# A change to a kernel

A Trainium2 kernel in raw Bass. Each change is traced through the code before it is run; then its result is given, and at the end why.

## The inputs

The reference program's inputs, by name, type and shape:

~~~text
L0_attn_x: float32 [16, 512, 256]
L0_attn_W_in: float32 [1024, 256]
L0_attn_A_log: float32 [512, 16]
L0_attn_W_B: float32 [16, 512]
L0_attn_W_C: float32 [16, 512]
L0_attn_W_dt: float32 [512, 512]
L0_attn_b_dt: float32 [512]
L0_attn_D: float32 [512]
L0_attn_output_gate: float32 [1]
L0_attn_W_out: float32 [256, 512]
L0_ffn_wqkv: float32 [2, 256, 1536]
L0_ffn_q_scale: float32 [2, 64]
L0_ffn_k_scale: float32 [2, 64]
L0_ffn_wo: float32 [2, 512, 256]
L0_ffn_ln_g: float32 [2, 256]
L0_ffn_ln_b: float32 [2, 256]
L0_ffn_w1: float32 [2, 256, 1364]
L0_ffn_b1: float32 [2, 1364]
L0_ffn_w2: float32 [2, 682, 256]
L0_ffn_b2: float32 [2, 256]
L0_c: float32 [16, 256]
L0_wmod: float32 [256, 1536]
~~~

## The kernel

This version passes the check below. Parts that the changes do not touch are left out, as marked.

~~~python
from contextlib import ExitStack
import numpy as np
import concourse.bass as bass
import concourse.mybir as mybir
from concourse.alu_op_type import AluOpType as ALU
ACT = mybir.ActivationFunctionType
F32 = mybir.dt.float32
BF16 = mybir.dt.bfloat16
I32 = mybir.dt.int32
F32R = mybir.dt.float32r
AX_X = mybir.AxisListType.X
P = 128
BATCH, SEQ, DIM = 16, 512, 256
CHUNKS = DIM // P
TILES = SEQ // P
# ... lines 16 to 23 left out
DEPTH, HEADS, DIM_HEAD, WINDOW = 2, 8, 64, 128
INNER = HEADS * DIM_HEAD
PAIRS = HEADS // 2
HID = int(DIM * 4 * 2 / 3)
HID_CHUNKS = -(-HID // P)
# ... lines 29 to 40 left out
    def __init__(self, sem, per_pass, unit=1):
        self.sem, self.per_pass, self.unit = sem, per_pass * unit, unit
    def at(self, done, k=0):
        return done * self.per_pass + (k * self.unit + 1)
# ... lines 45 to 50 left out
class Banks:
    def __init__(self, tiles, full, uses):
        self.tiles, self.full = tiles, full
        self.where, self.count, self.before, last = {}, [0] * len(tiles), {}, {}
        for name, bank, signal, k in uses:
# ... lines 56 to 63 left out
    def tile(self, name):
        return self.tiles[self.where[name][0]]
    def wait_free(self, eng, done, name):
        signal, k = self.before[name]
        if not (isinstance(done, int) and done == 0 and k < 0):
            eng.wait_ge(signal.sem, signal.at(done, k))
    def wait_full(self, eng, done, name):
        bank, k = self.where[name]
        eng.wait_ge(self.full[bank], done * self.count[bank] + k + 1)
    def filled(self, instruction, name):
        instruction.then_inc(self.full[self.where[name][0]], 1)
def host_constants():
    eye = np.eye(P, dtype=np.float32)
    mean = np.full((P, P), 1.0 / DIM, np.float32)
# ... lines 78 to 137 left out
        self.slot = dict(zip(uses, places))
# ... lines 139 to 143 left out
class WorkBanks:
# ... lines 145 to 147 left out
    def wait_free(self, eng, s, name):
        at = next(n for n, use in enumerate(self.uses) if use[0] == name)
        turn = s - self.uses[at][2]
        until = {}
        for bank in self.uses[at][1]:
            for back in (0, -1, -2):
                held = self.uses[:at] if back == 0 else self.uses
                found = [use for use in held if bank in use[1] and self.happens(turn + back + use[2])]
                if found:
                    _, _, lead, signal, k = found[-1]
                    until[signal] = max(until.get(signal, (back + lead, k)), (back + lead, k))
                    break
        for signal, (back, k) in until.items():
            eng.wait_ge(signal.sem, signal.at(turn + back, k))
# ... lines 162 to 164 left out
def mixer_pass(nc, inp, mod, x1_dram, stack_dram, bc_dram):
    with ExitStack() as ctx:
        def sb(name, shape, dt=F32):
            return ctx.enter_context(nc.sbuf_tensor("a_" + name, shape, dt))
# ... lines 169 to 171 left out
        def signal(name, per_pass, unit=1):
            signals.append(Signal(sem(name), per_pass, unit))
            return signals[-1]
# ... lines 175 to 179 left out
        ident = sb("ident", [P, P])
# ... lines 181 to 199 left out
        xn = sb("xn", [P, TILES, DIM])
# ... lines 201 to 293 left out
        uses, turn = [], 0
# ... lines 295 to 310 left out
        def load_wait(eng, s, ring, loaded, k):
            i = ring.slot[k]
            wait(eng, loaded[i], s, sum(ring.slot[n] == i for n in ring.slot if n <= k))
        def pipeline(eng, steps):
            def one_pass(i, parity, leads):
                for name, lead, *at in MIXER_SCHEDULE:
                    if lead in leads and name in steps:
                        steps[name](i + lead, (parity + lead) % 2, *at)
            one_pass(-1, 1, (1,))
            one_pass(0, 0, (0, 1))
            with eng.Fori(0, BATCH // 2 - 1) as j:
                one_pass(2 * j + 1, 1, (-1, 0, 1))
                one_pass(2 * j + 2, 0, (-1, 0, 1))
            one_pass(BATCH - 1, 1, (-1, 0))
            one_pass(BATCH, 0, (-1,))
# ... lines 326 to 370 left out
        def _(pe):
# ... lines 372 to 440 left out
            def project_out(s, slot, m):
# ... lines 442 to 456 left out
        def _(act):
# ... lines 458 to 460 left out
            def copy_input(s, slot, c):
                wait(act, x1_done, s - 2, CHUNKS)
                wait(act, x_turned, s, c + 1)
                nc.scalar.activation(x_t[slot][:, c, :], bank(f"xT{c}"), ACT.Copy).then_inc(x_t_done.sem, 1)
            def statistics(s, slot, _):
                wait(act, h_turned, s - 1, CHUNKS)
                wait(act, x_loaded, s, 1)
                for t in range(TILES):
                    nc.scalar.activation(xn[:, t, :], xt[:, t, :], ACT.Copy, accum_out=neg_mean[:, t:t + 1]).then_inc(total_done.sem, 1)
                wait(act, total_done, s, TILES)
                nc.scalar.activation(neg_mean[:], neg_mean[:], ACT.Copy, scale=-1.0 / DIM).then_inc(mean_done.sem, 1)
# ... lines 472 to 491 left out
            def cut_upper(s, slot, c):
                wait(act, z_full, s - 1, INNER_CHUNKS)
                wait(act, h_done, s, c + 1)
                nc.scalar.activation(h_upper[:, c, :].bitcast(F32R), bank(f"hT{c}"), ACT.Copy).then_inc(h_upper_done.sem, 1)
            def copy_x(s, slot, m):
                wait(act, skip_begun, s - 2, 2)
                wait(act, xs_full, s, m + 1)
                nc.scalar.activation(xs[slot][:, m, :], bank(f"xs{m}"), ACT.Copy).then_inc(xs_done.sem, 1)
            def copy_z(s, slot, m):
                wait(act, gated_done, s - 2, INNER_CHUNKS)
                wait(act, z_full, s, m + 1)
                nc.scalar.activation(sz[slot][:, m, :], bank(f"z{m}"), ACT.Copy).then_inc(z_done.sem, 1)
# ... lines 504 to 507 left out
            def copy_bc(s, slot, _):
                wait(act, bc_stored, s - 1, 1)
                wait(act, bc_full, s, 1)
                nc.scalar.activation(bc[:], bank("bc0")[0:2 * STATES, :], ACT.Copy).then_inc(bc_done.sem, 1)
            def upper_bc(s, slot, _):
                wait(act, input_vec, s - 2, len(by_vector))
                wait(act, bc_full, s, 1)
                nc.scalar.activation(bc_parts[slot][0:32, :], bank("bc0")[0:2 * STATES, :], ACT.Copy).then_inc(parts_upper.sem, 1)
            def middle_bc(s, slot, _):
                wait(act, parts_done, s - 1, 1)
                wait(act, parts_rest, s, 1)
                nc.scalar.activation(bc_mid[:], bank("bc0")[0:2 * STATES, :], ACT.Copy).then_inc(parts_mid.sem, 1)
                nc.scalar.activation(bc_parts[slot][32:64, :], bank("bc0")[0:2 * STATES, :], ACT.Copy).then_inc(parts_mid.sem, 1)
# ... lines 521 to 567 left out
        def _(dve):
# ... lines 569 to 582 left out
            def step_size(s, slot, half):
# ... lines 584 to 586 left out
                nc.vector.tensor_tensor(sp_p[:], sp_p[:], work[:], ALU.mult).then_inc(series_done.sem, 1)
                step(1)
                nc.vector.scalar_tensor_tensor(sp_p[:], sp_p[:], -0.5, work[:], ALU.add, ALU.mult).then_inc(series_done.sem, 1)
                step(2)
                nc.vector.scalar_tensor_tensor(work[:], sp_p[:], 1.0, work[:], ALU.add, ALU.mult).then_inc(series_done.sem, 1)
# ... lines 592 to 594 left out
            def scan_input(s, slot, q):
# ... lines 596 to 600 left out
                nc.vector.tensor_tensor(slots[q % 2][:], u[slot][:, d, :].unsqueeze(1).to_broadcast([P, GROUP, SEQ]),
                                        slots[q % 2][:], ALU.mult).then_inc(input_vec.sem, 1)
            def scan(s, slot, q):
# ... lines 604 to 614 left out
                nc.vector.tensor_tensor_scan(flat(h), flat(factor), flat(term), 0.0, ALU.mult, ALU.add).then_inc(scan_done.sem, 1)
            def gate(s, slot, d):
                wait(dve, sum_done, s, 2 * GROUPS * (d // 2) + 2 * GROUPS - 1 + d % 2)
                wait(dve, silu_done, s, 1)
                nc.vector.tensor_tensor(yv[slot][:, d, :], y_sum[d % 2][:], sz[slot][:, d, :], ALU.mult).then_inc(gated_done.sem, 1)
            def residual(s, slot, m):
                wait(dve, x1_stored, s - 1, 1)
                wait(dve, out_full, s, m + 1)
                nc.vector.scalar_tensor_tensor(x1_t[:, m, :], bank(f"out{m}"), mod[:, 2 * MOD_GATE_A + m, bass.ds(s, 1)],
                                               x_t[slot][:, m, :], ALU.mult, ALU.add).then_inc(x1_done.sem, 1)
# ... lines 625 to 638 left out
        def _(pool):
            def add_parts(s, slot, half):
                pair = slice(2 * half, 2 * half + 2)
                wait(pool, log_chosen, s, half + 1)
                nc.gpsimd.tensor_tensor(dt[slot][:, pair, :], dt[slot][:, pair, :], sp_ln[:], ALU.add).then_inc(dt_sum.sem, 1)
                wait(pool, dt_sum, s, half + 1)
                wait(pool, xs_done, s, INNER_CHUNKS)
                nc.gpsimd.tensor_tensor(u[slot][:, pair, :], dt[slot][:, pair, :], xs[slot][:, pair, :], ALU.mult)\
                    .then_inc(u_done.sem, 1)
                wait(pool, u_done, s, half + 1)
                nc.gpsimd.tensor_tensor(dt[slot][:, pair, 0:1], half_cut[:], half_cut[:], ALU.add).then_inc(dt_done.sem, 1)
            def scan_input(s, slot, q):
# ... lines 651 to 657 left out
                nc.gpsimd.tensor_tensor(state[state_ring.slot[q]][:], u[slot][:, d, :].unsqueeze(1).to_broadcast([P, GROUP, SEQ]),
                                        b_wide[b_ring.slot[k]][:], ALU.mult).then_inc(input_pool.sem, 1)
            def times_c(s, slot, q):
                load_wait(pool, s, c_ring, c_loaded, q // 2)
                wait(pool, scan_done, s, q + 1)
                h = state[state_ring.slot[q]]
# ... lines 664 to 684 stand in the diff
    SEQS = DEPTH * BATCH
    with ExitStack() as ctx:
        def sb(name, shape, dt=F32):
            return ctx.enter_context(nc.sbuf_tensor("b_" + name, shape, dt))
# ... lines 689 to 691 left out
        def signal(name, per_pass, unit=1):
            signals.append(Signal(sem(name), per_pass, unit))
            return signals[-1]
# ... lines 695 to 697 left out
        ident, mean_mat = (squares[:, i, :] for i in range(2))
        mask = squares[:, 2:4, :].rearrange("p a b -> p (a b)")
        w_qkv = [sb(f"w_qkv{i}", [P, CHUNKS, 3 * INNER]) for i in range(2)]
        w_o = sb("w_o", [P, PAIRS, DIM])
        w_1 = [sb(f"w_1{i}", [P, CHUNKS, W_1_COLS]) for i in range(2)]
        w_2 = sb("w_2", [P, HID_CHUNKS, DIM])
        rotary = [sb(f"rotary{l}", [P, TILES, 2, 2, DIM_HEAD]) for l in range(DEPTH)]
        ln_g = sb("ln_g", [P, SEQS, CHUNKS])
        ln_b = sb("ln_b", [P, SEQS, CHUNKS])
        b_1a = sb("b_1a", [P, SEQS, HID_CHUNKS])
        b_1g = sb("b_1g", [P, SEQS, HID_CHUNKS])
# ... lines 709 to 714 stand in the diff
        hx_upper, hx_lower = (sb(f"hx_part{i}", [P, CHUNKS, SEQ]) for i in range(2))
        qk_rate = sb("qk_rate", [P, 2, HEADS])
        qk = sb("qk", [P, 2, INNER])
        by_cos = sb("by_cos", [P, 2, INNER])
        qk_rot = sb("qk_rot", [P, 2, INNER])
        qk_sq = qk_rot
        q_t = sb("q_t", [P, PAIRS, SEQ])
        k_t = sb("k_t", [P, PAIRS, SEQ])
        v = [sb(f"v{i}", [P, TILES, INNER]) for i in range(2)]
        scores = [sb(f"scores{i}", [P, HEADS, 2 * WINDOW]) for i in range(2)]
        probs_t = [sb(f"probs_t{i}", [P, 2 * HEADS, WINDOW]) for i in range(2)]
        row_max = sb("row_max", [P, TILES, HEADS])
# ... lines 727 to 733 stand in the diff
        xc = sb("xc", [P, CHUNKS, SEQ])
        rstd = sb("rstd", [P, SEQ])
        x2_sum = rstd
        hn = xc
        hn_upper, hn_lower = (sb(f"hn_part{i}", [P, CHUNKS, SEQ]) for i in range(2))
        gelu = [sb(f"gelu{i}", [P, SEQ]) for i in range(2)]
        h2 = sb("h2", [P, HID_CHUNKS, SEQ])
        sq = h2[:, 0:CHUNKS, :]
        x1_t = gelu
        tokens = h2[:, CHUNKS:2 * CHUNKS, :]
# ... lines 744 to 748 left out
        def by_head(x):
            return x[:].rearrange("p x (h d) -> p x h d", d=DIM_HEAD)
        def for_heads(table, width):
            return table.unsqueeze(2).to_broadcast([P, 2, HEADS, width])
        def tokens_of(x):
            return x.rearrange("p c s -> p (c s)").rearrange("p (t d) -> p t d", d=DIM)
        def hid_rows(m):
            return min(P, HID - m * P)
# ... lines 757 to 768 left out
        k_t_done = signal("k_t_done", TILES)
        v_done = signal("v_done", TILES)
        masked_done = signal("masked_done", TILES * PAIRS)
# ... lines 772 to 778 stand in the diff
        on_dve = [x for n, x in enumerate(turn_uses) if n % 2 == 1]
        probs_t_act = signal("probs_t_act", len(on_act))
        probs_t_dve = signal("probs_t_dve", len(on_dve))
        x_res_loaded = signal("x_res_loaded", 1, 16)
        x2_done = signal("x2_done", CHUNKS)
# ... lines 784 to 792 left out
        gelu_done = signal("gelu_done", HID_CHUNKS)
        h2_done = signal("h2_done", HID_CHUNKS)
# ... lines 795 to 808 left out
        def use_next(stage, name, reader, k):
            uses.append((name, next_bank[stage], reader, k))
            next_bank[stage] ^= 1
        for name, k, *i in SCHEDULE:
            if name in ("pq", "pk"):
                use_next(1, f"{name[1]}{k}", qk_done, 2 * k + (1 if name == "pq" else 2))
            elif name == "ptr":
                use_next(1, f"q_t{k}", q_t_done, k + 1)
                use_next(1, f"k_t{k}", k_t_done, k + 1)
            elif name == "v":
                use_next(1, f"v{k}", v_done, k + 1)
            elif name == "wo":
                use_next(3, f"wo{k}", x2_done, k + 1)
            elif name == "mean":
                use_next(3, "mean", xc_done, CHUNKS)
            elif name == "var":
                use_next(3, "var", ln_done, 1)
            elif name == "ga":
                use_next(3, f"g{k}", gelu_done if k < HID // P else h2_done, k + 1)
                if k < HID // P:
                    use_next(3, f"a{k}", h2_done, k + 1)
            elif name == "wd":
                use_next(3, f"wd{k}", x_out_done, k + 1)
            elif name == "score":
                g = i[0]
# ... lines 834 to 843 stand in the diff
        def keys_of(w):
            return (0, 2 * WINDOW) if w else (WINDOW, 2 * WINDOW)
        def pipeline(eng, steps):
            def one_pass(i, parity, stages, layers):
                for name, *at in SCHEDULE:
                    stage, lead = STAGE[name], LEAD[STAGE[name]]
                    if name in FIRST_LAYER + LAST_LAYER and stage in stages and layers[stage] != (name in LAST_LAYER):
                        continue
                    if stage in stages and name in steps:
                        of = [layers[stage]] if stage in layers else []
                        steps[name](i + lead, (parity + lead) % 2, *of, *at)
            def passes(first, end, layers):
                with eng.Fori(first // 2, end // 2) as j:
                    one_pass(2 * j + 1, 1, (1, 2, 3), layers)
                    one_pass(2 * j + 2, 0, (1, 2, 3), layers)
            one_pass(-1, 1, (1,), {1: 0})
            one_pass(0, 0, (1, 2), {1: 0})
            passes(1, BATCH - 1, {1: 0, 3: 0})
            one_pass(BATCH - 1, 1, (1, 2, 3), {1: 1, 3: 0})
            one_pass(BATCH, 0, (1, 2, 3), {1: 1, 3: 0})
            passes(BATCH + 1, SEQS - 1, {1: 1, 3: 1})
            one_pass(SEQS - 1, 1, (2, 3), {3: 1})
            one_pass(SEQS, 0, (3,), {3: 1})
        with nc.Block() as block:
            @block.vector
            def _(dve):
                nc.vector.memset(eps_bias[:], LN_EPS)
                nc.vector.memset(norm_bias[:], 0.5 * float(np.log(SCREEN)))
# ... lines 872 to 877 stand in the diff
        def _(sp):
            def load_qkv():
                for i, done in enumerate(qkv_loaded):
                    at = slice(i * INNER, (i + 1) * INNER)
# ... lines 882 to 888 left out
            def load_w_2(l):
                whole = HID // P
                sp.dma_start(w_2[:, 0:whole, :], inp["L0_ffn_w2"][l, 0:whole * P].rearrange("(c p) f -> p c f", p=P))\
                    .then_inc(w_2_loaded, 16)
                sp.dma_start(w_2[0:HID - whole * P, whole, :], inp["L0_ffn_w2"][l, whole * P:HID]).then_inc(w_2_loaded, 16)
# ... lines 894 to 904 left out
            def load_res(s, slot, _):
                sp.wait_ge(x2_done.sem, x2_done.at(s))
# ... lines 907 to 909 left out
            def store(s, slot, layer, _):
# ... lines 911 to 917 left out
            def load_x1(s, slot, layer, _):
                sp.wait_ge(h2_done.sem, h2_done.at(s, HID_CHUNKS))
# ... lines 920 to 928 left out
        def _(pe):
# ... lines 930 to 966 left out
            def score(s, slot, w, g):
# ... lines 968 to 971 left out
                first = w * WINDOW - (WINDOW - lo)
                for h in range(2):
                    psum.wait_free(pe, s, f"s{w}_{g}_{h}")
                for n in range(2):
                    for h in range(2):
                        at, p = slice(h * DIM_HEAD, (h + 1) * DIM_HEAD), 2 * g + n
                        last = nc.tensor.matmul(s_banks[h][:, n * 2 * WINDOW + lo:n * 2 * WINDOW + hi],
                                                q_t[at, p, w * WINDOW:(w + 1) * WINDOW],
                                                k_t[at, p, first:first + hi - lo], start=True, stop=True)
                        if n:
                            psum.filled(last, f"s{w}_{g}_{h}")
            def turn_probs(s, slot, w, i):
                name, blocks = f"pt{w}_{i}", blocks_of(w, i)
                psum.wait_free(pe, s, name)
                pe.wait_ge(probs_done.sem, probs_done.at(s, PAIRS * w + blocks[-1][0] // 2 + 1))
                for n, (h, blk) in enumerate(blocks):
                    last = nc.tensor.transpose(psum.tile(name)[:, n * P:(n + 1) * P],
                                               scores[w % 2][:, h, blk * WINDOW:(blk + 1) * WINDOW], ident)
                psum.filled(last, name)
            def attend(s, slot, w):
                by_act, by_dve = probs_t_until(w)
                pe.wait_ge(probs_t_act.sem, probs_t_act.at(s, by_act))
                pe.wait_ge(probs_t_dve.sem, probs_t_dve.at(s, by_dve))
# ... lines 995 to 1013 stand in the diff
                if m == 0:
                    pe.wait_ge(o_t_done.sem, o_t_done.at(s, TILES))
                    pe.wait_ge(w_o_loaded, 16 * (layer + 1))
                product(s, f"wo{m}", w_o, m * P, [o_t[:, p, :] for p in range(PAIRS)])
            def mean(s, slot, layer, _):
                pe.wait_ge(x2_added.sem, x2_added.at(s, 1))
                psum.wait_free(pe, s, "mean")
                psum.filled(nc.tensor.matmul(psum.tile("mean")[:], mean_mat, x2_sum[:], start=True, stop=True), "mean")
            def var(s, slot, layer, _):
                pe.wait_ge(sq_added.sem, sq_added.at(s, 1))
                psum.wait_free(pe, s, "var")
                psum.filled(nc.tensor.matmul(psum.tile("var")[:], mean_mat, sq[:, 0, :], start=True, stop=True), "var")
            def gate_and_value(s, slot, layer, m):
# ... lines 1027 to 1031 left out
                for stem, at in ((("g", whole + m), ("a", m)) if m < whole else (("g", 2 * whole),)):
# ... lines 1033 to 1039 left out
                    psum.filled(last, f"{stem}{m}")
            def project_down(s, slot, layer, m):
                psum.wait_free(pe, s, f"wd{m}")
                if m == 0:
# ... lines 1044 to 1051 stand in the diff
                for t in range(2):
                    for c in range(CHUNKS):
                        at, tile = t * DIM + c * P, 2 * i + t
# ... lines 1055 to 1061 stand in the diff
            def square_qk(s, slot, layer, w):
                act.wait_ge(qk_sum_done.sem, qk_sum_done.at(s, w))
                for i, stem in enumerate("qk"):
                    psum.wait_full(act, s, f"{stem}{w}")
# ... lines 1066 to 1071 left out
            def copy_q(s, slot, layer, w):
                if not (isinstance(s, int) and s == 0):
                    act.wait_ge(masked_done.sem, masked_done.at(s - 1, PAIRS * (w + 1)))
                psum.wait_full(act, s, f"q_t{w}")
                nc.scalar.activation(q_t[:, :, w * P:(w + 1) * P],
                                     psum.tile(f"q_t{w}")[:].rearrange("p (n c) -> p n c", c=P), ACT.Copy).then_inc(q_t_done.sem, 1)
            def values(s, slot, layer, t):
                psum.wait_full(act, s, f"v{t}")
                nc.scalar.activation(v[slot][:, t, :], psum.tile(f"v{t}")[:], ACT.Copy).then_inc(v_done.sem, 1)
            def exponentials(s, slot, w):
                lo, hi = keys_of(w)
                act.wait_ge(row_bias_done.sem, row_bias_done.at(s, w + 1))
                for h in range(HEADS):
                    e = nc.scalar.activation(scores[w % 2][:, h, lo:hi], scores[w % 2][:, h, lo:hi], ACT.Exp,
                                             bias=row_bias[:, w, h:h + 1], accum_out=row_sum[:, w, h:h + 1])
                    if h % 2:
                        e.then_inc(probs_done.sem, 1)
            def copy_turned(s, slot, w, i):
# ... lines 1090 to 1104 stand in the diff
                nc.scalar.activation(sq, xc[:], ACT.Square).then_inc(sq_done.sem, 1)
            def deviation(s, slot, layer, _):
                act.wait_ge(xn_done.sem, xn_done.at(s))
                psum.wait_full(act, s, "var")
                nc.scalar.activation(rstd[:], psum.tile("var")[:], ACT.Ln, bias=eps_bias[:]).then_inc(ln_done.sem, 1)
                act.wait_ge(ln_done.sem, ln_done.at(s, 1))
                nc.scalar.activation(rstd[:], rstd[:], ACT.Exp, scale=-0.5).then_inc(rstd_done.sem, 1)
            def affine(s, slot, layer, _):
                act.wait_ge(h2_done.sem, h2_done.at(s))
                act.wait_ge(xn_done.sem, xn_done.at(s, 1))
                for c in range(CHUNKS):
                    nc.scalar.activation(hn[:, c, :], xc[:, c, :], ACT.Identity, scale=ln_g[:, bass.ds(s, 1), c],
                                         bias=ln_b[:, bass.ds(s, 1), c]).then_inc(hn_done.sem, 1)
            def gate(s, slot, layer, m):
                rows = hid_rows(m)
# ... lines 1120 to 1124 left out
                nc.scalar.activation(gelu[m % 2][0:rows, :], psum.tile(f"g{m}")[at:at + rows, :], ACT.Gelu,
                                     bias=b_1g[at:at + rows, bass.ds(s, 1), m]).then_inc(gelu_done.sem, 1)
                if m == HID_CHUNKS - 1:
                    nc.scalar.preload_act_table_set(EXP_AND_LN)
            def copy_tokens(s, slot, layer, i):
                act.wait_ge(turned[i].sem, turned[i].at(s - BATCH, 1))
                nc.scalar.activation(tokens_of(tokens)[:, 2 * i:2 * i + 2, :],
# ... lines 1132 to 1138 stand in the diff
                pool.wait_ge(qk_rot_done.sem, qk_rot_done.at(s, w))
# ... lines 1140 to 1146 stand in the diff
                x = x[:, :, 0:SEQ]
                nc.vector.tensor_copy(upper[:].bitcast(F32R), x).then_inc(signal.sem, 1)
                dve.wait_ge(signal.sem, signal.at(s, 1))
# ... lines 1150 to 1153 left out
            def cut_hn(s, slot, layer, _):
                dve.wait_ge(hn_done.sem, hn_done.at(s, CHUNKS))
                cut_parts(s, hn, hn_upper, hn_lower, hn_cut)
            def sum_squares(s, slot, layer, w):
                dve.wait_ge(qk_sq_done.sem, qk_sq_done.at(s, 2 * w + 2))
                nc.vector.tensor_reduce(qk_rate[:].rearrange("p x h -> p (x h)"),
                                        qk_sq[:].rearrange("p x (h d) -> p (x h) d", d=DIM_HEAD), AX_X, ALU.add)\
# ... lines 1161 to 1163 left out
            def normalise_qk(s, slot, layer, w):
                dve.wait_ge(by_cos_done.sem, by_cos_done.at(s, w))
                dve.wait_ge(qk_rate_done.sem, qk_rate_done.at(s, w + 1))
                for i, stem in enumerate("qk"):
                    psum.wait_full(dve, s, f"{stem}{w}")
                    nc.vector.tensor_tensor(qk[:, i, :].rearrange("p (h d) -> p h d", d=DIM_HEAD),
                                            psum.tile(f"{stem}{w}")[:].rearrange("p (h d) -> p h d", d=DIM_HEAD),
                                            qk_rate[:, i, :].unsqueeze(2).to_broadcast([P, HEADS, DIM_HEAD]),
                                            ALU.mult).then_inc(qk_done.sem, 1)
            def times_sin(s, slot, layer, w):
                half = DIM_HEAD // 2
                dve.wait_ge(qk_done.sem, qk_done.at(s, 2 * w + 2))
                for i in range(2):
                    to, source = slice(i * half, (i + 1) * half), slice((1 - i) * half, (2 - i) * half)
                    nc.vector.tensor_tensor(by_head(qk_rot)[:, :, :, to], by_head(qk)[:, :, :, source],
                                            for_heads(rotary[layer][:, w, 1, :, to], half), ALU.mult).then_inc(by_sin_done.sem, 1)
            def add_rotated(s, slot, layer, w):
                dve.wait_ge(by_cos_done.sem, by_cos_done.at(s, w + 1))
                dve.wait_ge(by_sin_done.sem, by_sin_done.at(s, 2 * w + 2))
                nc.vector.tensor_tensor(qk_rot[:], qk_rot[:], by_cos[:], ALU.add).then_inc(qk_rot_done.sem, 1)
            def copy_k(s, slot, layer, w):
                if not (isinstance(s, int) and s == 0):
                    dve.wait_ge(masked_done.sem, masked_done.at(s - 1, PAIRS * min(w + 2, TILES)))
# ... lines 1187 to 1189 left out
            def mask_scores(s, slot, w, g):
# ... lines 1191 to 1195 left out
                for h in range(2):
# ... lines 1197 to 1199 left out
                    for n in range(2):
                        at, head = n * 2 * WINDOW, 2 * (2 * g + n) + h
                        last = nc.vector.tensor_tensor_reduce(
                            out=scores[w % 2][:, head, lo:hi], in0=s_banks[h][:, at + lo:at + hi], in1=mask[:, lo:hi],
                            scale=1.0, scalar=MASKED, op0=ALU.add, op1=ALU.max, accum_out=row_max[:, w, head:head + 1])
                    last.then_inc(masked_done.sem, 1)
                if g == 1:
                    dve.wait_ge(masked_done.sem, masked_done.at(s, PAIRS * (w + 1)))
                    nc.vector.tensor_scalar(row_bias[:, w, :], row_max[:, w, :], -1.0, None, ALU.mult).then_inc(row_bias_done.sem, 1)
            def copy_turned(s, slot, w, i):
                if (w, i) in on_dve:
# ... lines 1211 to 1226 stand in the diff
                nc.vector.tensor_tensor(plain(x2, c), psum.tile(f"wo{c}")[:], x_res[:, c, :], ALU.add).then_inc(x2_done.sem, 1)
                if c == CHUNKS - 1:
                    dve.wait_ge(x2_done.sem, x2_done.at(s, CHUNKS))
                    dve.wait_ge(xn_done.sem, xn_done.at(s))
                    nc.vector.tensor_tensor(x2_sum[:], shifted(x2, 0), shifted(x2, 1), ALU.add).then_inc(x2_added.sem, 1)
            def add_squares(s, slot, layer, _):
                dve.wait_ge(sq_done.sem, sq_done.at(s, 1))
                nc.vector.tensor_tensor(sq[:, 0, :], sq[:, 0, :], sq[:, 1, :], ALU.add).then_inc(sq_added.sem, 1)
            def centre(s, slot, layer, _):
                dve.wait_ge(x2_done.sem, x2_done.at(s, CHUNKS))
# ... lines 1237 to 1239 left out
                psum.wait_full(dve, s, "mean")
                for c in range(CHUNKS):
                    nc.vector.tensor_tensor(xc[:, c, :], shifted(x2, c), psum.tile("mean")[:], ALU.subtract).then_inc(xc_done.sem, 1)
            def normalise_tokens(s, slot, layer, _):
                dve.wait_ge(rstd_done.sem, rstd_done.at(s, 1))
                dve.wait_ge(sq_done.sem, sq_done.at(s, 1))
                nc.vector.tensor_tensor(xc[:], xc[:], rstd[:].unsqueeze(1).to_broadcast([P, CHUNKS, SEQ]),
                                        ALU.mult).then_inc(xn_done.sem, 1)
            def gated(s, slot, layer, m):
                rows = hid_rows(m)
# ... lines 1250 to 1254 left out
                nc.vector.scalar_tensor_tensor(h2[0:rows, m, :], psum.tile(name)[0:rows, :], b_1a[0:rows, bass.ds(s, 1), m],
                                               gelu[m % 2][0:rows, :], ALU.add, ALU.mult).then_inc(h2_done.sem, 1)
            def finish(s, slot, layer, c):
                psum.wait_full(dve, s, f"wd{c}")
                nc.vector.scalar_tensor_tensor(x_out[:, c, :], psum.tile(f"wd{c}")[:], b_2[:, bass.ds(s, 1), c],
                                               plain(x2, c), ALU.add, ALU.add).then_inc(x_out_done.sem, 1)
            def add_x1(s, slot, layer, c):
                b = s - BATCH
                dve.wait_ge(x1_loaded.sem, x1_loaded.at(b, CHUNKS))
                dve.wait_ge(x_out_done.sem, x_out_done.at(s, c + 1))
# ... lines 1265 to 1271 stand in the diff
        loaded, b_1_loaded = ctx.enter_context(nc.semaphore("v_loaded")), ctx.enter_context(nc.semaphore("v_b_1_loaded"))
        small = [ctx.enter_context(nc.sbuf_tensor(f"v_small{i}", [P, DEPTH, x.shape[2]], F32))
                 for i, x in enumerate((ln_g, ln_b, b_2, b_1a, b_1g))]
        g, b, b2, b1a, b1g = small
        tables = ctx.enter_context(nc.sbuf_tensor("v_tables", [P, TILES, 2, 2, DIM_HEAD], F32))
        scales = ctx.enter_context(nc.sbuf_tensor("v_scales", [P, DEPTH, 2, 2, DIM_HEAD], F32))
        half, whole, rest = DIM_HEAD // 2, HID // P, HID % P
        next_qkv = [ctx.enter_context(nc.sbuf_tensor(f"v_next_qkv{i}", [P, CHUNKS, 3 * INNER], F32)) for i in range(2)]
        next_w_1 = [ctx.enter_context(nc.sbuf_tensor(f"v_next_w_1{i}", [P, CHUNKS, W_1_COLS], F32)) for i in range(2)]
        wholes = [ctx.enter_context(nc.sbuf_tensor(f"v_whole{i}", [P, CHUNKS, cols], F32))
                  for i, cols in enumerate((3 * INNER, W_1_COLS, W_1_COLS, 3 * INNER))]
# ... lines 1283 to 1355 left out
def setup_weights(nc, inp, banks, ident, mean_mat, pick, picks, w_in_t, w_dt_t, w_bc_t, w_out_t,
                  neg_a, b_dt, skip_d, mod, ln_eps):
    with ExitStack() as ctx:
        def sb(name, shape, dt=F32):
            return ctx.enter_context(nc.sbuf_tensor("s_" + name, shape, dt))
# ... lines 1361 to 1370 left out
        gate = sb("gate", [P, 1])
# ... lines 1372 to 1391 left out
        with nc.Block() as block:
            @block.sync
            def _(sp):
                sp.dma_start(ident[:], inp["c_squares"][:, 0:P]).then_inc(squares_loaded, 16)
# ... lines 1396 to 1404 left out
            def _(act):
                act.dma_start(pick[:], inp["c_pick"]).then_inc(small_loaded, 16)
                act.dma_start(a_log[:], inp["L0_attn_A_log"].rearrange("(c p) n -> p c n", p=P)).then_inc(small_loaded, 16)
                with nc.allow_non_contiguous_dma(reason="three short vectors"):
                    act.dma_start(b_dt[:], inp["L0_attn_b_dt"].rearrange("(c p) -> p c", p=P)).then_inc(small_loaded, 16)
                    act.dma_start(skip_d[:], inp["L0_attn_D"].rearrange("(c p) -> p c", p=P)).then_inc(small_loaded, 16)
                    act.dma_start(gate[:], inp["L0_attn_output_gate"].rearrange("(a b) -> a b", a=1)
                                  .to_broadcast([P, 1])).then_inc(small_loaded, 16)
# ... lines 1413 to 1415 left out
                nc.scalar.activation(gate[:], gate[:], ACT.Sigmoid).then_inc(gate_step, 1)
# ... lines 1417 to 1440 left out
            def _(dve):
# ... lines 1442 to 1463 left out
                for i, g in enumerate((MOD_GATE_A, MOD_GATE_B)):
                    part, at = mod[:, 2 * g:2 * g + 2, :], slice(2 * i, 2 * i + 2)
                    nc.vector.tensor_scalar(sign[:, at], part, 0.0, 2.0, ALU.is_ge, ALU.mult).then_inc(mod_step, 1)
                    nc.vector.scalar_tensor_tensor(size[:, at], part, -1.0, part, ALU.mult, ALU.max).then_inc(mod_step, 1)
# ... lines 1468 to 1499 left out
~~~

## The check

Each version is built for the chip and then run in the instruction-level simulator with its race detector on. The run must end, and the outputs must be finite and agree with the reference within bounds. A version can fail by a data race, a semaphore race, a deadlock, NaN or inf, wrong values, a read of memory that it has not written, or a refusal by the build. The simulator fills memory that was never written with NaN and refuses most reads of bytes that still belong to an earlier tile.

## Change 1, to the kernel above

~~~diff
--- before.py
+++ after.py
@@ -664,21 +664,21 @@
                 nc.gpsimd.tensor_tensor(h[:], h[:], c_wide[c_ring.slot[q // 2]][:], ALU.mult).then_inc(cmul_done.sem, 1)
             pipeline(pool, {"dtadd": add_parts, "mul": scan_input, "cmul": times_c})
 STEPS = {1: "hxload hxs pq pk psq pss prate pnorm prot padd ptr ptc v vc",
-         2: "resload score mask exp pt att onorm ot otc",
+         2: "resload score mask exp rate rx rt rtc pt att onorm",
          3: "wo add mean cen sq sqs var dev xn hn hns ga gelu gated wd fin store sum turn turnc x1load outstore"}
 STAGE = {step: stage for stage, steps in STEPS.items() for step in steps.split()}
 FIRST_LAYER, LAST_LAYER = ("store",), ("sum", "turn", "turnc", "x1load", "outstore")
 LEAD = {1: 1, 2: 0, 3: -1}
 ORDER = """
-mask:0.0 exp:0 score:0.0 add:0 mask:0.1 hxs:0 add:1 mask:1.0 cen:0 mask:1.1 wo:0 score:0.1 psq:0 sq:0 wo:1 score:1.0
-pq:0 pss:0 hxload:0 sqs:0 mean:0 score:1.1 pnorm:0 pk:0 prate:0 pt:0.0 pt:0.1 score:2.0 exp:1 mask:2.0 resload:0
-prot:0 var:0 v:0 padd:0 pt:1.0 vc:0 onorm:0 att:0 score:2.1 ptc:0 dev:0 mask:2.1 pt:1.1 ptr:0 psq:1 pq:1 x1load:0 pk:1
-pt:1.2 pss:1 pt:1.3 prate:1 score:3.0 pnorm:1 ot:0 att:1 mask:3.0 prot:1 exp:2 padd:1 xn:0 otc:0 vc:1 v:1 ptc:1
-score:3.1 onorm:1 hns:0 hn:0 pt:2.0 outstore:0 ptr:1 mask:3.1 pq:2 pk:2 psq:2 pss:2 gated:0 pt:2.1 pt:2.2 ga:0 ga:1
-gated:1 gelu:0 prate:2 pnorm:2 pt:2.3 ot:1 prot:2 gelu:1 padd:2 gated:2 onorm:2 exp:3 vc:2 gelu:2 otc:1 ga:2 gated:3
-v:2 att:2 ga:3 gelu:3 store:0 gated:4 gelu:4 pt:3.0 ptc:2 ptr:2 pt:3.1 psq:3 ga:4 gelu:5 pss:3 gated:5 ga:5 prate:3
-fin:0 pq:3 pk:3 pt:3.2 wd:0 turnc:0 pt:3.3 pnorm:3 wd:1 prot:3 att:3 turnc:1 sum:0 turn:0 fin:1 turn:1 ot:2 ptr:3
-sum:1 padd:3 onorm:3 ptc:3 otc:2 otc:3 ot:3 v:3 vc:3
+hxload:0 score:0.0 exp:0 psq:0 hxs:0 mask:0.0 wo:0 wo:1 add:0 score:0.1 add:1 resload:0 mask:0.1 pq:0 sq:0 cen:0
+prate:0 mask:1.0 mean:0 score:1.0 pss:0 pk:0 pt:0.0 pt:0.1 score:1.1 sqs:0 mask:1.1 pnorm:0 var:0 dev:0 rate:0 rx:0
+rt:0 rtc:0 att:0 exp:1 v:0 score:2.0 vc:0 prot:0 onorm:0 padd:0 ptr:0 xn:0 ptc:0 pq:1 pk:1 psq:1 mask:2.0 hn:0 pss:1
+pt:1.0 pt:1.1 score:2.1 prate:1 pt:1.2 mask:2.1 pnorm:1 pt:1.3 mask:3.0 prot:1 exp:2 vc:1 padd:1 score:3.0 v:1 rate:1
+rx:1 rt:1 rtc:1 att:1 onorm:1 ptr:1 ptc:1 pss:2 pq:2 pk:2 psq:2 pt:2.0 prate:2 pt:2.1 mask:3.1 score:3.1 pt:2.2
+pnorm:2 exp:3 pt:2.3 prot:2 v:2 padd:2 vc:2 ptc:2 hns:0 rate:2 rx:2 rt:2 rtc:2 att:2 onorm:2 pss:3 ptr:2 pq:3 pk:3
+ga:0 psq:3 prate:3 gated:0 gelu:0 pt:3.0 pt:3.1 pnorm:3 gated:1 gelu:1 ga:1 prot:3 pt:3.2 gelu:2 pt:3.3 v:3 ga:2
+rate:3 rx:3 rt:3 rtc:3 att:3 gated:2 vc:3 gelu:3 gelu:4 ptr:3 padd:3 gated:3 onorm:3 ga:3 gated:4 ga:4 ptc:3 gated:5
+x1load:0 fin:0 gelu:5 sum:0 ga:5 wd:0 wd:1 turnc:0 turn:0 fin:1 store:0 sum:1 turn:1 turnc:1 outstore:0
 """
 SCHEDULE = steps_of(ORDER)
 def stack_pass(nc, inp, mod, x1_dram, stack_dram, parts_dram, out):
@@ -709,6 +709,7 @@
         b_2 = sb("b_2", [P, SEQS, CHUNKS])
         load_stack_weights(nc, inp, squares, rotary, ln_g, ln_b, b_1a, b_1g, b_2, w_qkv, w_1, parts_dram)
         eps_bias = sb("eps_bias", [P, 1])
+        one = sb("one", [P, 1])
         norm_bias = sb("norm_bias", [P, 1])
         waiter = sb("waiter", [P, TILES * PAIRS])
         hx = sb("hx", [P, CHUNKS, SEQ + 1])
@@ -727,7 +728,8 @@
         row_bias = sb("row_bias", [P, TILES, HEADS])
         row_sum = sb("row_sum", [P, TILES, HEADS])
         row_rate = sb("row_rate", [P, TILES, HEADS])
-        o = [sb(f"o{i}", [P, INNER]) for i in range(2)]
+        rate_t = sb("rate_t", [P, PAIRS, WINDOW])
+        rate_wide = sb("rate_wide", [P, HEADS, DIM_HEAD])
         o_t = sb("o_t", [P, PAIRS, SEQ])
         x_res = sb("x_res", [P, CHUNKS, SEQ])
         x2 = sb("x2", [P, CHUNKS, SEQ + 1])
@@ -772,7 +774,8 @@
         row_bias_done = signal("row_bias_done", TILES)
         probs_done = signal("probs_done", TILES * PAIRS)
         row_rate_done = signal("row_rate_done", TILES)
-        o_done = signal("o_done", TILES)
+        rate_wide_done = signal("rate_wide_done", TILES)
+        rate_t_done = signal("rate_t_done", TILES)
         o_t_done = signal("o_t_done", TILES)
         turn_uses = [(w, i) for w in range(TILES) for i in range(4 if w else 2)]
         on_act = [x for n, x in enumerate(turn_uses) if n % 2 == 0]
@@ -834,10 +837,10 @@
                 uses += [(f"s{k}_{g}_{h}", 4 + h, masked_done, PAIRS * k + 2 * g + h + 1) for h in range(2)]
             elif name == "pt":
                 use_next(2, f"pt{k}_{i[0]}", *probs_t_signal(k, i[0]))
-            elif name == "ot":
-                use_next(2, f"ot{k}", o_t_done, k + 1)
+            elif name == "rt":
+                use_next(2, f"r{k}", rate_t_done, k + 1)
             elif name == "att":
-                use_next(2, f"o{k}", o_done, k + 1)
+                use_next(2, f"o{k}", o_t_done, k + 1)
         psum = Banks(banks_all, [sem(f"full{i}") for i in range(8)], uses)
         def blocks_of(w, i):
             return [(2 * i + h, blk) for h in range(2) for blk in range(2)] if w else [(4 * i + h, 1) for h in range(4)]
@@ -872,6 +875,9 @@
                 nc.vector.memset(hx[:, 1, 0:1], 0.0)
                 nc.vector.memset(x2[:, 1, 0:1], 0.0)
                 nc.vector.memset(row_sum[:], 0.0)
+                nc.vector.memset(w_2[:, HID_CHUNKS - 1, :], 0.0)
+                nc.vector.memset(h2[:, HID_CHUNKS - 1, :], 0.0)
+                nc.vector.memset(one[:], 1.0)
         start_signals(nc, signals)
         block = ctx.enter_context(nc.Block())
         @block.sync
@@ -995,19 +1001,22 @@
                 if w == 0:
                     pe.wait_ge(v_done.sem, v_done.at(s, TILES))
                 psum.wait_free(pe, s, f"o{w}")
-                for h in range(HEADS):
-                    blocks = (0, 1) if w else (1,)
+                blocks = (0, 1) if w else (1,)
+                for p in range(PAIRS):
                     for blk in blocks:
-                        last = nc.tensor.matmul(psum.tile(f"o{w}")[:, h * DIM_HEAD:(h + 1) * DIM_HEAD], probs_t[w % 2][:, 2 * h + blk, :],
-                                                v[slot][:, w - 1 + blk, h * DIM_HEAD:(h + 1) * DIM_HEAD],
-                                                start=(blk == blocks[0]), stop=(blk == 1))
+                        for h in range(2):
+                            at = (2 * p + h) * DIM_HEAD
+                            last = nc.tensor.matmul(psum.tile(f"o{w}")[h * DIM_HEAD:(h + 1) * DIM_HEAD, p * WINDOW:(p + 1) * WINDOW],
+                                                    v[slot][:, w - 1 + blk, at:at + DIM_HEAD], probs_t[w % 2][:, 2 * (2 * p + h) + blk, :],
+                                                    start=(blk == blocks[0]), stop=(blk == 1))
                 psum.filled(last, f"o{w}")
-            def turn_output(s, slot, w):
-                pe.wait_ge(o_done.sem, o_done.at(s, w + 1))
-                psum.wait_free(pe, s, f"ot{w}")
+            def turn_rate(s, slot, w):
+                pe.wait_ge(rate_wide_done.sem, rate_wide_done.at(s, w + 1))
+                psum.wait_free(pe, s, f"r{w}")
                 for p in range(PAIRS):
-                    last = nc.tensor.transpose(psum.tile(f"ot{w}")[:, p * P:(p + 1) * P], o[w % 2][:, p * P:(p + 1) * P], ident)
-                psum.filled(last, f"ot{w}")
+                    last = nc.tensor.transpose(psum.tile(f"r{w}")[:, p * WINDOW:(p + 1) * WINDOW],
+                                               rate_wide[:, 2 * p:2 * p + 2, :].rearrange("p h d -> p (h d)"), ident)
+                psum.filled(last, f"r{w}")
             def project_out(s, slot, layer, m):
                 if m == 0 and layer == DEPTH - 1:
                     pe.wait_ge(tokens_done.sem, tokens_done.at(s - BATCH))
@@ -1044,8 +1053,7 @@
                     pe.wait_ge(w_2_loaded, 16 * 2 * (layer + 1))
                 for k in range(HID_CHUNKS):
                     pe.wait_ge(h2_done.sem, h2_done.at(s, k + 1))
-                    last = nc.tensor.matmul(psum.tile(f"wd{m}")[:], w_2[0:hid_rows(k), k, m * P:(m + 1) * P],
-                                            h2[0:hid_rows(k), k, :], start=(k == 0), stop=(k == HID_CHUNKS - 1))
+                    last = nc.tensor.matmul(psum.tile(f"wd{m}")[:], w_2[:, k, m * P:(m + 1) * P], h2[:, k, :], start=(k == 0), stop=(k == HID_CHUNKS - 1))
                 psum.filled(last, f"wd{m}")
             def turn_sum(s, slot, layer, i):
                 pe.wait_ge(y_done.sem, y_done.at(s - BATCH, CHUNKS))
@@ -1055,7 +1063,7 @@
                         last = nc.tensor.transpose(psum.tile(f"wd{i}")[:, at:at + P], x_out[:, c, tile * P:(tile + 1) * P], ident)
                 last.then_inc(turned[i].sem, 1)
             pipeline(pe, {"pq": project_q, "pk": project_k, "ptr": turn_qk, "v": values, "score": score, "pt": turn_probs,
-                          "att": attend, "ot": turn_output, "wo": project_out, "mean": mean, "var": var,
+                          "att": attend, "rt": turn_rate, "wo": project_out, "mean": mean, "var": var,
                           "ga": gate_and_value, "wd": project_down, "turn": turn_sum})
         @block.scalar
         def _(act):
@@ -1090,15 +1098,15 @@
                 if (w, i) in on_act:
                     name = f"pt{w}_{i}"
                     psum.wait_full(act, s, name)
-                    act.wait_ge(o_done.sem, o_done.at(s, max(w - 1, 0)))
+                    act.wait_ge(o_t_done.sem, o_t_done.at(s, max(w - 1, 0)))
                     to = probs_t[w % 2][:, 4 * i:4 * i + 4, :] if w else probs_t[0][:, 8 * i + 1:8 * i + 8:2, :]
                     nc.scalar.activation(to, psum.tile(name)[:].rearrange("p (n c) -> p n c", c=P), ACT.Copy)\
                         .then_inc(probs_t_act.sem, 1)
-            def copy_output(s, slot, w):
-                psum.wait_full(act, s, f"ot{w}")
-                act.wait_ge(x2_done.sem, x2_done.at(s))
-                nc.scalar.activation(o_t[:, :, w * WINDOW:(w + 1) * WINDOW],
-                                     psum.tile(f"ot{w}")[:].rearrange("p (n c) -> p n c", c=P), ACT.Copy).then_inc(o_t_done.sem, 1)
+            def copy_rate(s, slot, w):
+                act.wait_ge(o_t_done.sem, o_t_done.at(s, w))
+                psum.wait_full(act, s, f"r{w}")
+                nc.scalar.activation(rate_t[:], psum.tile(f"r{w}")[:].rearrange("p (n c) -> p n c", c=WINDOW), ACT.Copy)\
+                    .then_inc(rate_t_done.sem, 1)
             def square(s, slot, layer, _):
                 act.wait_ge(x_out_done.sem, x_out_done.at(s))
                 act.wait_ge(xc_done.sem, xc_done.at(s, CHUNKS))
@@ -1132,7 +1140,7 @@
                                      psum.tile(f"wd{i}")[:].rearrange("p (t d) -> p t d", d=DIM), ACT.Copy).then_inc(tokens_done.sem, 1)
             nc.scalar.preload_act_table_set(EXP_AND_LN)
             pipeline(act, {"psq": square_qk, "prate": rate_qk, "ptc": copy_q, "vc": values, "exp": exponentials, "pt": copy_turned,
-                           "otc": copy_output, "sq": square, "dev": deviation, "hn": affine, "gelu": gate, "turnc": copy_tokens})
+                           "rtc": copy_rate, "sq": square, "dev": deviation, "hn": affine, "gelu": gate, "turnc": copy_tokens})
         @block.gpsimd
         def _(pool):
             def times_cos(s, slot, layer, w):
@@ -1140,7 +1148,13 @@
                 pool.wait_ge(qk_done.sem, qk_done.at(s, 2 * w + 2))
                 nc.gpsimd.tensor_tensor(by_head(by_cos), by_head(qk), for_heads(rotary[layer][:, w, 0], DIM_HEAD), ALU.mult)\
                     .then_inc(by_cos_done.sem, 1)
-            pipeline(pool, {"prot": times_cos})
+            def widen_rate(s, slot, w):
+                pool.wait_ge(row_rate_done.sem, row_rate_done.at(s, w + 1))
+                pool.wait_ge(rate_t_done.sem, rate_t_done.at(s, w))
+                nc.gpsimd.tensor_tensor(rate_wide[:], row_rate[:, w, :].unsqueeze(2).to_broadcast([P, HEADS, DIM_HEAD]),
+                                        one[:].unsqueeze(2).to_broadcast([P, HEADS, DIM_HEAD]), ALU.mult)\
+                    .then_inc(rate_wide_done.sem, 1)
+            pipeline(pool, {"prot": times_cos, "rx": widen_rate})
         @block.vector
         def _(dve):
             def cut_parts(s, x, upper, lower, signal):
@@ -1211,16 +1225,16 @@
                     psum.wait_full(dve, s, f"pt{w}_{i}")
                     to = probs_t[w % 2][:, 4 * i:4 * i + 4, :] if w else probs_t[0][:, 8 * i + 1:8 * i + 8:2, :]
                     nc.vector.tensor_copy(to, psum.tile(f"pt{w}_{i}")[:].rearrange("p (n c) -> p n c", c=P)).then_inc(probs_t_dve.sem, 1)
-            def normalise(s, slot, w):
+            def invert_sums(s, slot, w):
                 dve.wait_ge(probs_done.sem, probs_done.at(s, PAIRS * (w + 1)))
                 nc.vector.reciprocal(row_rate[:, w, :], row_sum[:, w, :]).then_inc(row_rate_done.sem, 1)
-                dve.wait_ge(row_rate_done.sem, row_rate_done.at(s, w + 1))
-                dve.wait_ge(o_t_done.sem, o_t_done.at(s, max(w - 1, 0)))
+            def normalise(s, slot, w):
+                dve.wait_ge(x2_done.sem, x2_done.at(s))
+                dve.wait_ge(rate_t_done.sem, rate_t_done.at(s, w + 1))
                 psum.wait_full(dve, s, f"o{w}")
-                nc.vector.tensor_tensor(o[w % 2][:].rearrange("p (h d) -> p h d", h=HEADS),
-                                        psum.tile(f"o{w}")[:].rearrange("p (h d) -> p h d", h=HEADS),
-                                        row_rate[:, w, :].unsqueeze(2).to_broadcast([P, HEADS, DIM_HEAD]),
-                                        ALU.mult).then_inc(o_done.sem, 1)
+                nc.vector.tensor_tensor(o_t[:, :, w * WINDOW:(w + 1) * WINDOW],
+                                        psum.tile(f"o{w}")[:].rearrange("p (n c) -> p n c", c=WINDOW), rate_t[:], ALU.mult)\
+                    .then_inc(o_t_done.sem, 1)
             def add_residual(s, slot, layer, c):
                 dve.wait_ge(x_res_loaded.sem, x_res_loaded.at(s, 1))
                 psum.wait_full(dve, s, f"wo{c}")
@@ -1265,7 +1279,7 @@
                 nc.vector.scalar_tensor_tensor(x_out[:, c, :], x_out[:, c, :], mod[:, 2 * MOD_GATE_B + c, bass.ds(b, 1)],
                                                x1_t[c][:], ALU.mult, ALU.add).then_inc(y_done.sem, 1)
             pipeline(dve, {"hxs": cut_hx, "hns": cut_hn, "pss": sum_squares, "pnorm": normalise_qk, "prot": times_sin, "padd": add_rotated, "ptc": copy_k,
-                           "mask": mask_scores, "pt": copy_turned, "onorm": normalise, "add": add_residual, "sqs": add_squares, "cen": centre,
+                           "mask": mask_scores, "pt": copy_turned, "rate": invert_sums, "onorm": normalise, "add": add_residual, "sqs": add_squares, "cen": centre,
                            "xn": normalise_tokens, "gated": gated, "fin": finish, "sum": add_x1})
 def load_stack_weights(nc, inp, squares, rotary, ln_g, ln_b, b_1a, b_1g, b_2, w_qkv, w_1, parts_dram):
     with ExitStack() as ctx:
~~~

### Trace

1. The diff, hunk by hunk.
- `STEPS`/`ORDER`: `ot`/`otc` go. `rate`, `rx`, `rt`, `rtc` come into stage 2, and the whole step order is new.
- Allocations: `one` [P,1] and `rate_t`, `rate_wide` (2048 B each per partition) replace two `o` buffers (2 x 2048 B).
- Signals: `rate_wide_done` and `rate_t_done` replace `o_done`.
- Bank uses: `r{k}` is read under `rate_t_done`, and `o{k}` is now read under `o_t_done`.
- Start block: memsets of `w_2[:, 5, :]`, `h2[:, 5, :]` and `one`.
- PE: `attend` is transposed, `turn_rate` replaces `turn_output`, and `project_down` uses 128 rows.
- ACT: `copy_rate` replaces `copy_output`, and `copy_turned` waits on `o_t_done`.
- Pool: `widen_rate`. DVE: `invert_sums`, and `normalise` writes `o_t`.

2. Is `attend` right in shape and flags? Stationary `v[slot][:, w - 1 + blk, at:at + DIM_HEAD]` is [128 keys, 64] and moving `probs_t[...]` is [128 keys, 128 queries]. The output is [64, 128] at partitions 0 or 64, columns p*128. Four pairs fill 512 fp32, one bank. For w=1, p=0 the issue order is blk0 h0 (start), blk0 h1 (start), blk1 h0, blk1 h1. The PSUM page of the Trainium skill says a first matmul clears bits over the bank in the quadrants it writes. h=0 writes quadrants 0-1 and h=1 writes 2-3, so the two open groups do not clear each other. Pair p=1 starts after pair 0 is complete. At w=0 only blk 1 runs, with start and stop both set. Closed by the `h * DIM_HEAD` partition offset.

3. Does the rate land in the same layout? `rate_wide[q, head, d]` is row_rate[q, head]. The transpose of heads 2p and 2p+1 gives [(h d), q], which is the layout of `o{w}` and of `o_t`. `normalise` has one PSUM and one SBUF input on DVE. `widen_rate` has SBUF operands only, so the ban on GpSimd in PSUM is not touched. `one` is written by memset in the start block.

4. Are the padded rows clean? HID = 682, so `whole` = 5 and the last chunk has 42 rows. `gated` and `load_w_2` write rows 0:42 of chunk 5, so rows 42:128 keep the zeros. `sq` is chunks 0-1 and `tokens` is chunks 2-3, so neither touches chunk 5. The memsets stand in the block before the one that holds the printed `load_w_2`.

5. Are the single buffers guarded? `rate_wide`: Pool waits `rate_t_done.at(s, w)`, so transpose w-1 has been read out. `rate_t`: ACT waits `o_t_done.at(s, w)`, so normalise w-1 is complete. `o_t`: DVE waits `x2_done.at(s)`, so both `wo` products of s-1 are consumed. `probs_t` on ACT: w=2 waits `o_t_done.at(s, 1)`, and normalise 0 had waited for attend 0. On DVE, `onorm:0` precedes every `pt:2.x` and waits for o0 full. Each of these closes.

6. Stage-2 banks: pt0.0 b0, pt0.1 b1, r0 b0, o0 b1, pt1.0 b0, pt1.1 b1, pt1.2 b0, pt1.3 b1, r1 b0, o1 b1, and so on, 22 uses. r2 follows pt2.2 (copied by ACT) and o2 follows pt2.3 (copied by DVE), both listed earlier in the order.

7. Does the new order let every engine advance? `one_pass` issues each engine's steps in listed order. Passes with both stages 1 and 2 begin at i=0 (stage 1 on s=1, stage 2 on s=0). At the head of the pass:
- DVE: hxs:0, mask:0.0, add, mask:0.1, cen:0, mask:1.0, pss:0, pt:0.1 (add and cen from pass 1 on).
- PE: score:0.0, score:0.1, pq:0, score:1.0, pk:0, pt:0.0.
- ACT: exp:0 blocks until mask:0.1, then psq:0.

None of these waits on something its own engine issues later. `mask:3.0` stands before `score:3.0`, but PE needs nothing that DVE issues after `mask:3.0` to get there.

8. Tile 0 of the transposes is listed `padd:0 ptr:0 xn:0 ptc:0`, and tile 1 `ptr:1 ptc:1`: writer before reader. Tile 2 differs: `prot:2 v:2 padd:2 vc:2 ptc:2 hns:0 rate:2 rx:2 rt:2 rtc:2 att:2 onorm:2 pss:3 ptr:2`. Here `ptc:2` comes before `ptr:2`, with the whole rate chain between them. Does a wait go round?
- `ptc` runs on two engines: `copy_q` on ACT and `copy_k` on DVE (`"ptc": copy_k`).
- DVE from here: prot:2, padd:2, ptc:2, hns:0 (no stage 3 in pass 0), rate:2, onorm:2, pss:3.
- PE from here: v:2, rt:2, att:2, ptr:2.
- Pool from here: prot:2, rx:2.

9. The values in pass 0. `copy_k(s=1, w=2)` first waits `masked_done.at(0, 16)` = 17, met by mask:3.1. Its remaining lines are left out. The bank table names `k_t2` as the tile it consumes (`k_t_done`, k + 1), and that tile is filled by `ptr:2` on PE, so a copy of it has to wait for that fill.
- PE reaches `turn_rate(0, 2)` first: `pe.wait_ge(rate_wide_done.sem, rate_wide_done.at(s, w + 1))` = 0*4 + 3 + 1 = 4. The starting unit plus rx:0 and rx:1 give 3.
- The fourth comes from `widen_rate(0, 2)`, which waits `row_rate_done.at(0, 3)` = 4, standing at 3 after rate:0 and rate:1.
- The fourth of that comes from `invert_sums(0, 2)` on DVE, listed after `ptc:2`.

So DVE waits for PE's ptr:2, PE waits at rt:2 for Pool's rx:2, and Pool waits for DVE's rate:2 behind the blocked copy.

10. Could something else break the ring? Apart from the starting unit, only `invert_sums` increments `row_rate_done` and only `widen_rate` increments `rate_wide_done`. The Trainium skill gives VectorE a strict FIFO queue, and for TensorE pulls only weight loads ahead, never one matmul past another, so ptr:2 cannot pass rt:2. ACT joins too: `copy_q` prints `psum.wait_full(act, s, f"q_t{w}")` and stands before rtc:2, so ACT halts on ptr:2 as well.

11. Is it also there for tile 3? `rate:3 ... rt:3 ... att:3 ... ptr:3 padd:3 ... ptc:3`: rate:3 precedes ptc:3, so there is no ring. The old order also listed `ptc:2 ptr:2`, but PE had no step between them that waited on a later DVE step.

12. Weighing. The data path, flags, buffers and zero padding hold in the printed lines. The order of tile 2 closes a cycle DVE, PE, Pool in pass 0, on every schedule, before any output is stored. The one unseen line is the wait of `copy_k` on its own bank; without it the copy would be a race, which is far less likely. The forecast is a deadlock.

Verdict before the run: it deadlocks (chance of passing: 4 in 100).

### Result

The version deadlocked.

~~~text
DeadlockException: Deadlock detected!
simulate(): machine quiescent with 8 timeline(s) still parked — deadlock:
  Core 0: PE waits for PL, PL waits for DVE, DVE waits for PE.
  The program has branches, so an instruction said to be still to come may never run.
  Core 0: PE is stuck at I-6690 (EventSemaphore, just before kernel.py:1017): b_rate_wide_done (Sem207) is 3 and must be >= 4. PL I-12650 (TensorTensor, kernel.py:1154) would add 1, but comes 1 instruction after I-12649, where PL is stuck; 29 more instructions would add to it.
  Core 0: PL is stuck at I-12649 (EventSemaphore, just before kernel.py:1154): b_row_rate_done (Sem206) is 3 and must be >= 4. DVE I-13193 (Reciprocal, kernel.py:1230) would add 1, but comes 1 instruction after I-13191, where DVE is stuck; 29 more instructions would add to it.
  Core 0: DVE is stuck at I-13191 (TensorCopy, kernel.py:1202): b_full0 (Sem239) is 17 and must be >= 18. PE I-6724 (Matmult, kernel.py:966) would add 1, but comes 30 instructions after I-6690, where PE is stuck; 62 more instructions would add to it.
  Core 0: SP is stuck at I-15897 (FusedRegOps, just before kernel.py:905): b_v_done (Sem202) is 8 and must be >= 9. ACT I-10890 (Activation, kernel.py:1088) would add 1, but comes 14 instructions after I-10867, where ACT is stuck; 24 more instructions would add to it.
  Core 0: ACT is stuck at I-10867 (Activation, kernel.py:1084): b_full1 (Sem240) is 16 and must be >= 17. PE I-6719 (Matmult, kernel.py:966) would add
~~~

## Trying a fix

Steps 8 to 10 found this ring: `b_full0` at 17 holds DVE's `ptc:2`, `b_row_rate_done` at 3 holds PL, `b_rate_wide_done` at 3 holds PE. A repair must put `ptc:2` behind `onorm:2`, yet before `pss:3`, since `pk:3` reuses the bank of `k_t2`.

~~~diff
--- before.py
+++ after.py
@@ -676,5 +676,5 @@
 pt:1.0 pt:1.1 score:2.1 prate:1 pt:1.2 mask:2.1 pnorm:1 pt:1.3 mask:3.0 prot:1 exp:2 vc:1 padd:1 score:3.0 v:1 rate:1
 rx:1 rt:1 rtc:1 att:1 onorm:1 ptr:1 ptc:1 pss:2 pq:2 pk:2 psq:2 pt:2.0 prate:2 pt:2.1 mask:3.1 score:3.1 pt:2.2
-pnorm:2 exp:3 pt:2.3 prot:2 v:2 padd:2 vc:2 ptc:2 hns:0 rate:2 rx:2 rt:2 rtc:2 att:2 onorm:2 pss:3 ptr:2 pq:3 pk:3
+pnorm:2 exp:3 pt:2.3 prot:2 v:2 padd:2 vc:2 hns:0 rate:2 rx:2 rt:2 rtc:2 att:2 onorm:2 ptr:2 ptc:2 pss:3 pq:3 pk:3
 ga:0 psq:3 prate:3 gated:0 gelu:0 pt:3.0 pt:3.1 pnorm:3 gated:1 gelu:1 ga:1 prot:3 pt:3.2 gelu:2 pt:3.3 v:3 ga:2
 rate:3 rx:3 rt:3 rtc:3 att:3 gated:2 vc:3 gelu:3 gelu:4 ptr:3 padd:3 gated:3 onorm:3 ga:3 gated:4 ga:4 ptc:3 gated:5
~~~

DVE now issues `rate:2` and ACT `rtc:2` before either waits for `ptr:2`, and both free the turned banks before `psq:3` and `pss:3` need `pq:3` and `pk:3`. PE's own order and the bank sequence stay as they were. Tile 3 and the gelu steps show no ring on paper. The risk is a race or a wrong value in a later pass, which the deadlock hid and left-out waits may decide; a pass is likelier. Chance of passing: 82 in 100.

The patched version passed the check.

The run passed, so the moved `ptc:2` cures the cycle; the patched version was not run on a chip. "A repair must put `ptc:2` behind `onorm:2`" is too strong: PE needs nothing of `onorm:2` to reach `ptr:2`, so listing `rate:2` ahead of `ptc:2` would also open the ring, and so would listing `ptr:2` ahead of `rt:2`. The place chosen gives up issuing `copy_k` ahead of `hns:0` and `onorm:2`. The rest of the change stays.

## Why change 1 failed

The rule comes from the code and the message: an engine issues in listed order, so a copy listed before the fill it waits for is safe only if PE can reach that fill without it and without any step listed after it on the copy's engine. The kernel before the change also listed `ptc:2 ptr:2`, adjacent, with no PE step between. A chip would hang too, since the skill gives VectorE and GpSimd strict FIFO queues and keeps matmuls in program order (not run there).

The trace in hindsight. Steps 8 and 9 decide it, and they hold. Step 9 rested on left-out lines: the bank wait of `copy_k`, inferred from the `k_t2` entry, and the starting unit of the signals. The message settles both, with DVE's wait on `b_full0` and the two counts at 3. Step 10's halt of ACT is confirmed by its wait on `b_full1`. The data path of steps 2 to 6 is in line with the patched version, which changes only the order and passes.

To carry over. When a step chain that crosses engines is inserted into a per-engine issue order, check every place where a consumer is listed before its producer: neither the producer nor a step its engine must pass first may wait, directly or through other engines, on that consumer or on a step listed after it on the consumer's engine.
